# A change to a kernel

A Trainium2 kernel in Tile for eight cores. Each change is traced through the code before it is run; then its result is given, and at the end why.

## The inputs

From the reference program:

~~~python
kernel_name = 'mk_audio_tower_d1_tok_audfeat1024_r4_910d22'
~~~

The reference program's inputs, by name, type and shape, before any split over the cores:

~~~text
x: bfloat16 [32, 250, 256]
L0_tok_ln_gamma: bfloat16 [512]
L0_tok_ln_beta: bfloat16 [512]
L0_tok_W: bfloat16 [256, 512]
L0_tok_b: bfloat16 [256]
L0_attn_W_q: bfloat16 [256, 256]
L0_attn_W_k: bfloat16 [256, 256]
L0_attn_W_v: bfloat16 [256, 256]
L0_attn_b_q: bfloat16 [256]
L0_attn_b_k: bfloat16 [256]
L0_attn_b_v: bfloat16 [256]
L0_ffn_shared_up: bfloat16 [1024, 256]
L0_ffn_shared_gate: bfloat16 [1024, 256]
L0_ffn_shared_down: bfloat16 [256, 1024]
L0_ffn_routed_up: bfloat16 [7, 1024, 256]
L0_ffn_routed_gate: bfloat16 [7, 1024, 256]
L0_ffn_routed_down: bfloat16 [7, 256, 1024]
L0_ffn_router_w: bfloat16 [7, 256]
~~~

## The kernel

This version passes the check below.

~~~python
from concourse import bass, mybir
from concourse.dve_ops import TENSOR_TENSOR_REDUCE
from concourse.masks import make_identity
F32 = mybir.dt.float32
BF = mybir.dt.bfloat16
F16 = mybir.dt.float16
I32 = mybir.dt.int32
ACT = mybir.ActivationFunctionType
ALU = mybir.AluOpType
AX = mybir.AxisListType
CORES = ("core_a", "core_b", "hbm")
NB, T, D, FI, E, DFF = 4, 125, 256, 512, 7, 1024
TOK = NB * T
SL = 2 * TOK
GROUP = [list(range(8))]
GROUPS = [[7], [0, 1], [2, 3, 4], [5, 6]]
def input_shard_spec():
    return {
        "x": (CORES, None, None),
        "L0_ffn_shared_gate": (CORES, None),
        "L0_ffn_shared_up": (CORES, None),
        "L0_ffn_shared_down": (None, CORES),
        "L0_ffn_routed_gate": (None, CORES, None),
        "L0_ffn_routed_up": (None, CORES, None),
        "L0_ffn_routed_down": (None, None, CORES),
    }
def two(ap):
    return ap.rearrange("p (j t) -> p j t", j=2)
def kernel(tc, ins, outs):
    nc = tc.nc
    with (
        tc.sbuf_pool(name="const", bufs=1) as cp,
        tc.sbuf_pool(name="work", bufs=2) as wp,
        tc.psum_pool(name="psum", bufs=1) as pp,
    ):
        k = Kernel(tc, nc, ins, outs[0], cp, wp, pp)
        with tc.manual_schedule(engines={nc.tensor.engine, nc.scalar.engine, nc.vector.engine, nc.gpsimd.engine}):
            with tc.sbuf_pool(name="early", bufs=1) as ep:
                k.front(ep)
            with tc.sbuf_pool(name="late", bufs=1, reuse_waits="tile") as lp:
                k.ffn(lp)
class Kernel:
    def __init__(self, tc, nc, ins, out, cp, wp, pp):
        self.tc, self.nc, self.ins, self.out = tc, nc, ins, out
        self.cp, self.wp, self.pp = cp, wp, pp
    def bank(self, shape, dt, tag="g"):
        return self.pp.tile(shape, dt, name=tag, tag=tag, bufs=4 if tag == "g" else 2)
    def front(self, ep):
        nc, ins, cp, wp, tc = self.nc, self.ins, self.cp, self.wp, self.tc
        zero = ep.tile([128, 512], BF, name="zero")
        nc.vector.memset(zero[:], 0.0)
        xt = ep.tile([T, NB, FI], BF, name="xt")
        wtok = ep.tile([128, 2, FI], BF, name="wtok")
        for b in range(NB):
            nc.sync.dma_start(out=xt[:, b, :], in_=ins["x"][b].rearrange("(t r) c -> t (r c)", r=2))
        gb = cp.tile([8, 128], BF, name="gb")
        rows = cp.tile([16, 128], BF, name="rows")
        nc.scalar.dma_start(out=gb[0:4, :], in_=ins["L0_tok_ln_gamma"].rearrange("(c p) -> c p", p=128))
        nc.scalar.dma_start(out=gb[4:8, :], in_=ins["L0_tok_ln_beta"].rearrange("(c p) -> c p", p=128))
        nc.scalar.dma_start(out=wtok[:], in_=ins["L0_tok_W"].rearrange("(k p) f -> p k f", p=128))
        nc.scalar.preload_act_table_set("natural_log_exp_and_others")
        ident = self.ident = cp.tile([128, 128], BF, name="ident")
        make_identity(nc, ident[:])
        eps = cp.tile([128, 1], F32, name="eps")
        nc.gpsimd.memset(eps[:], 1e-5)
        ones = cp.tile([1, 128], BF, name="ones")
        nc.gpsimd.memset(ones[:], 1.0)
        btok = cp.tile([1, D], BF, name="btok")
        nc.gpsimd.dma_start(out=btok[:], in_=ins["L0_tok_b"].rearrange("(o d) -> o d", o=1))
        nc.gpsimd.dma_start(out=rows[0:2, :], in_=ins["L0_attn_b_q"].rearrange("(c p) -> c p", p=128))
        nc.gpsimd.dma_start(out=rows[2:16, :], in_=ins["L0_ffn_router_w"].rearrange("e (c p) -> (e c) p", p=128))
        bv = cp.tile([T, D], BF, name="bv")
        nc.gpsimd.dma_start(out=bv[:], in_=ins["L0_attn_b_v"].rearrange("(o d) -> o d", o=1).broadcast_to([T, D]))
        wq = ep.tile([128, 2, D], BF, name="wq")
        wk = ep.tile([128, 2, D], BF, name="wk")
        wv = ep.tile([128, 2, D], BF, name="wv")
        gn = ep.tile([128, 8, D], BF, name="gn")
        un = ep.tile([128, 8, D], BF, name="un")
        dn = ep.tile([128, 2, 8, 128], BF, name="dn")
        nc.sync.dma_start(out=gn[:, 7, :], in_=ins["L0_ffn_shared_gate"][:, :])
        nc.sync.dma_start(out=un[:, 7, :], in_=ins["L0_ffn_shared_up"][:, :])
        nc.sync.dma_start(out=dn[:, :, 7, :], in_=ins["L0_ffn_shared_down"].rearrange("(k p) f -> p k f", p=128))
        nc.sync.dma_start(out=wq[:], in_=ins["L0_attn_W_q"].rearrange("(k p) f -> p k f", p=128))
        nc.sync.dma_start(out=wk[:], in_=ins["L0_attn_W_k"].rearrange("(k p) f -> p k f", p=128))
        nc.sync.dma_start(out=wv[:], in_=ins["L0_attn_W_v"].rearrange("(k p) f -> p k f", p=128))
        for a, b in ((0, 2), (2, 7)):
            nc.sync.dma_start(out=gn[:, a:b, :], in_=ins["L0_ffn_routed_gate"][a:b].rearrange("e p h -> p e h"))
            nc.sync.dma_start(out=un[:, a:b, :], in_=ins["L0_ffn_routed_up"][a:b].rearrange("e p h -> p e h"))
            for k in range(2):
                nc.sync.dma_start(out=dn[:, k, a:b, :], in_=ins["L0_ffn_routed_down"][a:b, k * 128:(k + 1) * 128, :].rearrange("e p f -> p e f"))
        mine = self.mine = [ep.tile([128, len(g), 768], BF, name=f"mine{i}") for i, g in enumerate(GROUPS)]
        full = self.full = [cp.tile([128, 8, len(g), 768], BF, name=f"full{i}") for i, g in enumerate(GROUPS)]
        self.w = {e: full[i][:, :, j, :] for i, g in enumerate(GROUPS) for j, e in enumerate(g)}
        self.nw = 0
        def warm(n):
            junk = self.pp.tile([128, 512], F32, name="junk", tag=f"acc{self.nw % 2}")
            self.nw += 1
            for _ in range(n):
                nc.tensor.matmul(junk[:], zero[:, 0:128], zero[:], start=True, stop=True)
        halves = []
        def wtrans(e):
            i, j = next((i, g.index(e)) for i, g in enumerate(GROUPS) if e in g)
            p = self.pp.tile([128, 768], BF, name="wt", tag=f"acc{self.nw % 2}")
            self.nw += 1
            for k in range(2):
                nc.tensor.transpose(p[:, k * 128:(k + 1) * 128], gn[:, e, k * 128:(k + 1) * 128], ident[:])
            for k in range(2):
                nc.tensor.transpose(p[:, 256 + k * 128:256 + (k + 1) * 128], un[:, e, k * 128:(k + 1) * 128], ident[:])
            for k in range(2):
                nc.tensor.transpose(p[:, 512 + k * 128:512 + (k + 1) * 128], dn[:, k, e, :], ident[:])
            for h in range(2):
                halves.append(lambda h=h: nc.scalar.copy(mine[i][:, j, h * 384:(h + 1) * 384], p[:, h * 384:(h + 1) * 384]))
        def evac(n=1):
            for _ in range(n):
                halves.pop(0)()
        def stats(src, mv, j, name):
            st = wp.tile([T, 6], F32, name=name + "st")
            nc.vector.bn_stats(st[:], src)
            return lambda: nc.vector.bn_aggr(mv[:, j, :], st[:])
        def rsqrt(mv, name):
            r = wp.tile([T, 2], F32, name=name + "rs")
            nc.scalar.activation(r[:], mv[:, :, 1], ACT.Ln, bias=eps[0:T, :])
            nc.scalar.activation(r[:], r[:], ACT.Exp, scale=-0.5)
            return r
        def normalise(dst, src, mv, r, j):
            nc.vector.tensor_scalar(dst, src, mv[:, j, 0:1], r[:, j:j + 1], ALU.subtract, ALU.mult)
        h1 = self.h2 = cp.tile([T, NB, D], F32, name="h1")
        hnT = ep.tile([128, 2, TOK], BF, name="hnT")
        xn = [ep.tile([T, 2, FI], BF, name=f"xn{g}") for g in range(2)]
        hn = [x[:, :, 0:D] for x in xn]
        xnT = [ep.tile([128, 4, 2, T], BF, name=f"xnT{g}") for g in range(2)]
        mv1 = [wp.tile([T, 2, 2], F32, name=f"mv1{g}") for g in range(2)]
        mv2 = [wp.tile([T, 2, 2], F32, name=f"mv2{g}") for g in range(2)]
        mv3 = [wp.tile([T, 2, 2], F32, name=f"mv3{g}") for g in range(2)]
        wtT = ep.tile([128, 4, D], BF, name="wtT")
        wtg = ep.tile([128, 4, D], BF, name="wtg")
        colf = cp.tile([128, 4], F32, name="colf")
        colb = cp.tile([128, 4], BF, name="colb")
        brow = cp.tile([1, D], BF, name="brow")
        S = [slice(2 * g * T, (2 * g + 2) * T) for g in range(2)]
        B2 = [slice(2 * g, 2 * g + 2) for g in range(2)]
        def x_transpose(g, j):
            p = self.bank([128, 4, T + 1], BF)
            for c in range(4):
                nc.tensor.transpose(p[:, c, 0:T], xn[g][:, j, c * 128:(c + 1) * 128], ident[0:T, 0:T])
            return lambda: (nc.scalar.copy if j else nc.vector.tensor_copy)(xnT[g][:, :, j, :], p[:, :, 0:T])
        def project(g, j):
            q = self.bank([T, D], F32)
            for c in range(4):
                nc.tensor.matmul(q[:], xnT[g][:, c, j, :], wtg[:, c, :], start=(c == 0), stop=False)
            nc.tensor.matmul(q[:], ones[:, 0:T], brow[:], start=False, stop=True)
            return lambda: nc.scalar.activation(h1[:, 2 * g + j, :], q[:], ACT.Relu)
        def hn_transpose(g):
            p = self.bank([128, 2, 2, T + 1], BF)
            for c in range(2):
                for j in range(2):
                    nc.tensor.transpose(p[:, c, j, 0:T], hn[g][:, j, c * 128:(c + 1) * 128], ident[0:T, 0:T])
            nc.vector.tensor_copy(hnT[:, :, S[g]].rearrange("p c (j t) -> p c j t", j=2), p[:, :, :, 0:T])
        qT = ep.tile([128, 2, TOK], BF, name="qT")
        kT = ep.tile([128, 2, TOK], BF, name="kT")
        bqs = cp.tile([128, 2], BF, name="bqs")
        rwt = cp.tile([128, 14], BF, name="rwt")
        self.rw = rwt[:].rearrange("p (e c) -> p c e", c=2)
        vt = ep.tile([T, NB, D], BF, name="vt")
        pe = ep.tile([T, NB, T], BF, name="pe")
        peT = ep.tile([T, NB, T], BF, name="peT")
        nmax = cp.tile([T, NB], F32, name="nmax")
        rinv = cp.tile([T, NB], F32, name="rinv")
        onec = cp.tile([128, 1], BF, name="onec")
        nc.gpsimd.memset(onec[:], 1.0)
        hn3 = self.hn3 = cp.tile([T, NB, D], F16, name="hn3")
        hn3T = self.hn3T = cp.tile([128, 2, TOK], BF, name="hn3T")
        ident16 = self.ident16 = cp.tile([128, 128], F16, name="ident16")
        nc.gpsimd.tensor_copy(ident16[:], ident[:])
        def qk(g):
            pk = self.bank([128, 2, 2 * T], F32)
            pq = self.bank([128, 2, 2 * T], F32)
            for p, w in ((pk, wk), (pq, wq)):
                for m in range(2):
                    for k in range(2):
                        nc.tensor.matmul(p[:, m, :], w[:, k, m * 128:(m + 1) * 128], hnT[:, k, S[g]], start=(k == 0), stop=(k == 1))
            nc.scalar.copy(kT[:, :, S[g]], pk[:])
            return lambda: nc.vector.tensor_scalar(qT[:, :, S[g]], pq[:], 0.0625, None, ALU.mult)
        def values(g):
            p = self.bank([T, 2, D], F32, "m")
            for j in range(2):
                b = 2 * g + j
                for k in range(2):
                    nc.tensor.matmul(p[:, j, :], hnT[:, k, b * T:(b + 1) * T], wv[:, k, :], start=(k == 0), stop=(k == 1))
            return lambda: nc.scalar.copy(vt[:, B2[g], :], p[:])
        def scores(g):
            sp = self.bank([T, 2, T], F32)
            for j in range(2):
                b = 2 * g + j
                kb = slice(b * T, (b + 1) * T)
                for k in range(2):
                    nc.tensor.matmul(sp[:, j, :], bqs[:, k:k + 1].broadcast_to([128, T]), kT[:, k, kb], start=(k == 0), stop=False)
                for k in range(2):
                    nc.tensor.matmul(sp[:, j, :], qT[:, k, kb], kT[:, k, kb], start=False, stop=(k == 1))
            return sp
        def rowmax(g, sp):
            nc.vector.tensor_reduce(nmax[:, B2[g]], sp[:], axis=AX.X, op=ALU.max, negate=True)
            for j in range(2):
                b = 2 * g + j
                nc.scalar.activation(pe[:, b, :], sp[:, j, :], ACT.Exp, bias=nmax[:, b:b + 1])
        def probs(g):
            p = self.bank([T, 2, T + 1], BF)
            for j in range(2):
                nc.tensor.transpose(p[:, j, 0:T], pe[:, 2 * g + j, :], ident[0:T, 0:T])
            nc.vector.tensor_copy(peT[:, B2[g], :], p[:, :, 0:T])
        def attend(g):
            z = self.bank([T, 2], F32, "m")
            p = self.bank([T, 2, D], F32)
            for j in range(2):
                nc.tensor.matmul(z[:, j:j + 1], peT[:, 2 * g + j, :], onec[0:T, :], start=True, stop=True)
            for j in range(2):
                b = 2 * g + j
                nc.tensor.matmul(p[:, j, :], peT[:, b, :], vt[:, b, :], start=True, stop=True)
            nc.vector.reciprocal(rinv[:, B2[g]], z[:])
            for j in range(2):
                b = 2 * g + j
                nc.vector.scalar_tensor_tensor(h1[:, b, :], p[:, j, :], rinv[:, b:b + 1], h1[:, b, :], ALU.mult, ALU.add)
        def stats3(g):
            fs = [stats(h1[:, 2 * g + j, :], mv3[g], j, "c") for j in range(2)]
            for f in fs:
                f()
            return rsqrt(mv3[g], "c")
        def ln3(g, r):
            for j in range(2):
                b = 2 * g + j
                normalise(hn3[:, b, :], h1[:, b, :], mv3[g], r, j)
        def hn3_transpose(g):
            p = self.bank([128, 2, 2, T + 1], F16)
            for j in range(2):
                for c in range(2):
                    nc.tensor.transpose(p[:, c, j, 0:T], hn3[:, 2 * g + j, c * 128:(c + 1) * 128], ident16[0:T, 0:T])
            nc.vector.tensor_copy(hn3T[:, :, S[g]].rearrange("p c (j t) -> p c j t", j=2), p[:, :, :, 0:T])
        gather = tc.collective(replica_groups=GROUP, shared_outs=[f[:] for f in full], sems=len(GROUPS))
        cc = gather.__enter__()
        def send(i):
            cc.remote_dma_broadcast_einops(full[i][:], mine[i][:], remote_sem=cc.sems[i], repeat="R p e f -> S p R e f")
        warm(8)
        rp = self.bank([128, 8], BF, "m")
        nc.tensor.transpose(rp[:], gb[:], ident[0:8, 0:8])
        a0 = stats(xt[:, 0, :], mv1[0], 0, "a")
        a1 = stats(xt[:, 1, :], mv1[0], 1, "a")
        a0()
        a1()
        r = rsqrt(mv1[0], "a")
        a0 = stats(xt[:, 2, :], mv1[1], 0, "a")
        nc.vector.tensor_copy(colf[:], rp[:, 0:4])
        nc.vector.tensor_copy(colb[:], rp[:, 4:8])
        for j in range(2):
            normalise(xn[0][:, j, :], xt[:, j, :], mv1[0], r, j)
        a0()
        for h in range(2):
            p = self.bank([128, 2, D], BF)
            for c in range(2):
                for k in range(2):
                    nc.tensor.transpose(p[:, c, k * 128:(k + 1) * 128], wtok[:, k, (2 * h + c) * 128:(2 * h + c + 1) * 128], ident[:])
            nc.scalar.copy(wtT[:, 2 * h:2 * h + 2, :], p[:])
        a1 = stats(xt[:, 3, :], mv1[1], 1, "a")
        a1()
        t0 = x_transpose(0, 0)
        t1 = x_transpose(0, 1)
        warm(2)
        for c in range(4):
            (nc.vector if c % 2 else nc.gpsimd).tensor_scalar(wtg[:, c, :], wtT[:, c, :], colf[:, c:c + 1], None, ALU.mult)
        t0()
        r = rsqrt(mv1[1], "a")
        t1()
        for j in range(2):
            normalise(xn[1][:, j, :], xt[:, 2 + j, :], mv1[1], r, j)
        bp = self.bank([1, D], F32, "m")
        nc.tensor.matmul(bp[:], ones[:, 0:1], btok[:], start=True, stop=False)
        for c in range(4):
            nc.tensor.matmul(bp[:], colb[:, c:c + 1], wtT[:, c, :], start=False, stop=(c == 3))
        nc.scalar.copy(brow[:], bp[:])
        u0 = project(0, 0)
        u1 = project(0, 1)
        t0 = x_transpose(1, 0)
        t1 = x_transpose(1, 1)
        u0()
        t0()
        u1()
        t1()
        a0 = stats(h1[:, 0, :], mv2[0], 0, "b")
        a1 = stats(h1[:, 1, :], mv2[0], 1, "b")
        a0()
        a1()
        wtrans(7)
        u0 = project(1, 0)
        u1 = project(1, 1)
        r = rsqrt(mv2[0], "b")
        u0()
        u1()
        for j in range(2):
            normalise(hn[0][:, j, :], h1[:, j, :], mv2[0], r, j)
        a0 = stats(h1[:, 2, :], mv2[1], 0, "b")
        a1 = stats(h1[:, 3, :], mv2[1], 1, "b")
        a0()
        a1()
        evac(2)
        send(0)
        wtrans(0)
        rp = self.bank([128, 16], BF, "m")
        nc.tensor.transpose(rp[:], rows[:], ident[0:16, 0:16])
        hn_transpose(0)
        nc.vector.tensor_scalar(bqs[:], rp[:, 0:2], 0.0625, None, ALU.mult)
        nc.vector.tensor_copy(rwt[:], rp[:, 2:16])
        r = rsqrt(mv2[1], "b")
        for j in range(2):
            normalise(hn[1][:, j, :], h1[:, 2 + j, :], mv2[1], r, j)
        evac(1)
        q0 = qk(0)
        q0()
        v0 = values(0)
        hn_transpose(1)
        v0()
        wtrans(1)
        for b in range(NB):
            nc.gpsimd.tensor_add(h1[:, b, :], h1[:, b, :], bv[:])
        sp0 = scores(0)
        rowmax(0, sp0)
        q1 = qk(1)
        q1()
        v1 = values(1)
        evac(1)
        probs(0)
        evac(1)
        sp1 = scores(1)
        rowmax(1, sp1)
        v1()
        evac(1)
        send(1)
        wtrans(2)
        attend(0)
        evac(1)
        wtrans(3)
        probs(1)
        r0 = stats3(0)
        evac(1)
        attend(1)
        wtrans(4)
        evac(1)
        ln3(0, r0)
        r1 = stats3(1)
        evac(1)
        nc.scalar.preload_act_table_set("silu_and_others")
        hn3_transpose(0)
        wtrans(5)
        ln3(1, r1)
        evac(2)
        hn3_transpose(1)
        evac(2)
        self.router()
        wtrans(6)
        evac(2)
        send(2)
        send(3)
        for i in range(len(GROUPS)):
            cc.wait_inc(cc.sems[i], 16, acquire=[full[i][:]])
        gather.__exit__(None, None, None)
    def router(self):
        nc, cp = self.nc, self.cp
        lp = self.bank([T, NB, E], F32, "m")
        for b in range(NB):
            for k in range(2):
                nc.tensor.matmul(lp[:, b, :], self.hn3T[:, k, b * T:(b + 1) * T], self.rw[:, k, :], start=(k == 0), stop=(k == 1))
        iot = cp.tile([T, 2, NB, E], F32, name="iot")
        nc.gpsimd.iota(iot[:], pattern=[[0, 2], [0, NB], [1, E]], base=0, channel_multiplier=0, allow_small_or_imprecise_dtypes=True)
        lg = cp.tile([T, NB, 8], F32, name="lg")
        nc.gpsimd.memset(lg[:, :, E:], -3.0e38)
        nc.vector.tensor_copy(lg[:, :, 0:E], lp[:])
        mx = cp.tile([T, NB, 8], F32, name="mx")
        ix = cp.tile([T, NB, 8], mybir.dt.uint32, name="ix")
        for b in range(NB):
            nc.vector.max(mx[:, b, :], lg[:, b, :])
        for b in range(NB):
            nc.vector.max_index(ix[:, b, :], mx[:, b, :], lg[:, b, :])
        top = ix[:, :, 0:2].rearrange("p b i -> p i b").unsqueeze(3).broadcast_to([T, 2, NB, E])
        oh = self.oh = cp.tile([T, 2, NB, E], F32, name="oh")
        lt = cp.tile([T, 2, NB, E], F32, name="lt")
        mk = self.mk = cp.tile([T, NB, E], BF, name="mk")
        cm = self.cm = cp.tile([T, NB, E], BF, name="cm")
        nc.vector.tensor_tensor(oh[:], iot[:], top, ALU.is_equal)
        nc.vector.tensor_tensor(lt[:], iot[:], top, ALU.is_gt)
        nc.vector.tensor_tensor(mk[:], oh[:, 0], oh[:, 1], ALU.add)
        nc.vector.tensor_tensor(cm[:], lt[:, 0], lt[:, 1], ALU.add)
        ld = self.ld = cp.tile([T, NB, E], F32, name="ld")
        nc.vector.tensor_tensor(ld[:], lg[:, :, 0:E], mx[:, :, 0:1].broadcast_to([T, NB, E]), ALU.subtract)
        self.th = cp.tile([T, NB, E], F32, name="th")
    def slots_pe(self):
        nc = self.nc
        mk, cm = self.mk, self.cm
        sl = self.sl = self.bank([T, NB, E], F32, "m")
        nc.tensor.matmul(sl[:], self.upper[0:T, 0:T], mk[:], start=True, stop=False)
        for b in range(3):
            nc.tensor.matmul(sl[:, b + 1:, :], self.allone[0:T, 0:T], mk[:, b:b + 1, :].broadcast_to([T, 3 - b, E]), start=False, stop=False, skip_group_check=True)
        for b in range(NB):
            nc.tensor.matmul(sl[:], self.allone[0:T, 0:T], cm[:, b:b + 1, :].broadcast_to([T, NB, E]), start=False, stop=(b == 3))
        cn = self.cn = self.bank([T, 2, E], F32, "m")
        for i, src in enumerate((mk, cm)):
            for b in range(NB):
                nc.tensor.matmul(cn[:, i, :], self.allone[0:T, 0:T], src[:, b, :], start=(b == 0), stop=(b == 3))
    def ffn(self, lp):
        tc, nc, cp, wp, pp = self.tc, self.nc, self.cp, self.wp, self.pp
        allone = self.allone = cp.tile([128, 128], BF, name="allone")
        nc.gpsimd.memset(allone[:], 1.0)
        upper = self.upper = cp.tile([128, 128], BF, name="upper")
        nc.gpsimd.affine_select(upper[:], allone[:], pattern=[[1, 128]], compare_op=ALU.is_gt, fill=0.0, base=0, channel_multiplier=-1)
        slots16 = cp.tile([T, SL], F16, name="slots16")
        nc.gpsimd.iota(slots16[:], pattern=[[1, SL]], base=0, channel_multiplier=0, allow_small_or_imprecise_dtypes=True)
        slotid = cp.tile([T, 8], F32, name="slotid")
        nc.gpsimd.iota(slotid[:], pattern=[[T, 8]], base=0, channel_multiplier=1, allow_small_or_imprecise_dtypes=True)
        xg = cp.tile([128, 2, SL + TOK], BF, name="xg")
        nc.gpsimd.memset(xg[:, :, SL:], 0.0)
        yt = [cp.tile([128, 2, TOK], BF, name=f"yt{i}") for i in range(2)]
        for t in yt:
            nc.gpsimd.memset(t[:], 0.0)
        acc = [pp.tile([T, 2, D], F32, name=f"acc{g}", tag=f"acc{g}") for g in range(2)]
        P = cp.tile([T, NB, SL], F16, name="P")
        s12 = cp.tile([T, 2, NB], F32, name="s12")
        cnt = cp.tile([1, 2, 8], I32, name="cnt")
        rng = cp.tile([T, 2, E], F32, name="rng")
        hbufs = [cp.tile([128, 8, TOK], BF, name="hs0"), lp.tile([128, 8, TOK], BF, name="hs1")]
        def slots_dve():
            nc.vector.memset(cnt[:], 1)
            tmp = cp.tile([T, 2, NB, E], F32, name="tmp")
            nc.vector.tensor_tensor(tmp[:], self.oh[:], self.sl[:].unsqueeze(1).broadcast_to([T, 2, NB, E]), ALU.mult)
            nc.vector.reduce_sum(s12[:], tmp[:], axis=AX.X)
            nc.vector.tensor_scalar(cnt[:, 0, 0:E], self.cn[0:1, 0, :], 1.0, None, ALU.max)
            nc.vector.tensor_copy(cnt[:, 1, 0:E], self.cn[0:1, 1, :])
            nc.vector.tensor_copy(rng[:, 0, :], self.cn[:, 1, :])
            nc.vector.tensor_tensor(rng[:, 1, :], self.cn[:, 0, :], rng[:, 0, :], ALU.add)
        pq = [wp.tile([T, TOK], F16, name=f"pq{i}", bufs=1) for i in range(2)]
        def build_p(h, b):
            c = slice(h * TOK, (h + 1) * TOK)
            q = pq[b % 2]
            nc.vector.tensor_scalar(q[:], slots16[:, c], s12[:, 0, b:b + 1], None, ALU.is_equal)
            nc.vector.tensor_scalar(P[:, b, c], slots16[:, c], s12[:, 1, b:b + 1], None, ALU.is_equal)
            if b % 2:
                for x in (b - 1, b):
                    nc.vector.tensor_tensor(P[:, x, c], P[:, x, c], pq[x % 2][:], ALU.add)
        def dispatch(h):
            for d in range(2):
                p = next_bank([128, TOK], F32) if h else self.bank([128, TOK], F32, "m")
                for b in range(NB):
                    nc.tensor.matmul(p[:], self.hn3[:, b, d * 128:(d + 1) * 128], P[:, b, h * TOK:(h + 1) * TOK], start=(b == 0), stop=(b == 3))
                nc.scalar.copy(xg[:, d, h * TOK:(h + 1) * TOK], p[:])
        ring = []
        def next_bank(shape, dt):
            ring.append(0)
            i = (len(ring) - 1) % 6
            return self.bank(shape, dt) if i < 4 or self.last else pp.tile(shape, dt, name="ga", tag=f"acc{i - 4}")
        self.last = False
        w = self.w[7]
        hs = hbufs[0]
        def sgate(r):
            g = self.bank([128, TOK], F32)
            u = self.bank([128, TOK], F32)
            for k in range(2):
                nc.tensor.matmul(g[:], w[:, r, k * 128:(k + 1) * 128], self.hn3T[:, k, :], start=(k == 0), stop=(k == 1))
            for k in range(2):
                nc.tensor.matmul(u[:], w[:, r, 256 + k * 128:256 + (k + 1) * 128], self.hn3T[:, k, :], start=(k == 0), stop=(k == 1))
            s = wp.tile([128, TOK], BF, name="s")
            v = wp.tile([128, TOK], BF, name="v")
            nc.scalar.activation(s[:], g[:], ACT.Silu)
            nc.scalar.copy(v[:], u[:])
            nc.vector.tensor_tensor(hs[:, r, :], s[:], v[:], ALU.mult)
        def sdown(r):
            for b in range(NB):
                nc.tensor.matmul(acc[b // 2][:, b % 2, :], hs[:, r, b * T:(b + 1) * T], w[:, r, 512:768],
                                 start=(r == 0 and b % 2 == 0), stop=(r == 7), skip_group_check=True)
        why = "counts and offsets of a 500-token top-2 dispatch, clamped to at least 1 when written"
        def load_regs(eng, row, lo, hi):
            return nc.values_load_multi_w_load_instructions(
                cnt[0:1, row, :], engines=[eng.engine], min_val=lo, max_val=hi, skip_runtime_bounds_check_because=why)[1]
        def widths(eng):
            ns = load_regs(eng, 0, 1, TOK)
            for i in range(0, 8, 4):
                eng.move_shape([eng.shape_register(e) for e in range(i, i + 4)], [[(1, ns[e]), (1, 1), (1, 1), (1, 1)] for e in range(i, i + 4)])
        pieces = [(h, b) for h in range(2) for b in range(NB)]
        for r in range(8):
            sgate(r)
            if r == 0:
                nc.scalar.activation(self.th[:], self.ld[:], ACT.Tanh, scale=0.5)
            if r == 1:
                self.slots_pe()
                slots_dve()
            if 1 <= r < 7:
                build_p(*pieces.pop(0))
            if r == 4:
                widths(nc.tensor)
            if r == 5:
                widths(nc.scalar)
            if r == 6:
                dispatch(0)
            if r == 7:
                widths(nc.vector)
                offv = load_regs(nc.vector, 1, 0, SL)
            if r >= 2:
                sdown(r - 2)
        def dyn(eng, e, ap):
            return ap.shape_from_register(eng.shape_register(e))
        W = cp.tile([T, NB, E], F16, name="W")
        ws = cp.tile([T, 8], F32, name="ws")
        em = cp.tile([T, 8, E], F32, name="em")
        def weight_ops():
            v = nc.vector
            ex = cp.tile([T, NB, E], F32, name="ex")
            den = cp.tile([T, NB, E], F32, name="den")
            zs = cp.tile([T, NB], F32, name="zs")
            ts = cp.tile([T, NB], F32, name="ts")
            em2 = cp.tile([T, 8, E], F32, name="em2")
            sid = slotid[:].unsqueeze(2).broadcast_to([T, 8, E])
            return [
                lambda: v.tensor_scalar(den[:], self.th[:], -1.0, 1.0, ALU.mult, ALU.add),
                lambda: v.reciprocal(den[:], den[:]),
                lambda: v.scalar_tensor_tensor(ex[:], self.th[:], 1.0, den[:], ALU.add, ALU.mult),
                lambda: v.reduce_sum(zs[:], ex[:], axis=AX.X),
                lambda: v.tensor_tensor(ex[:], ex[:], self.mk[:], ALU.mult),
                lambda: v.reduce_sum(ts[:], ex[:], axis=AX.X),
                lambda: v.scalar_tensor_tensor(ts[:], zs[:], 1e-9, ts[:], ALU.mult, ALU.add),
                lambda: v.reciprocal(ts[:], ts[:]),
                lambda: v.tensor_tensor(W[:], ex[:], ts[:].unsqueeze(2).broadcast_to([T, NB, E]), ALU.mult),
                lambda: v.tensor_tensor(em[:], sid, rng[:, 0:1, :].broadcast_to([T, 8, E]), ALU.is_ge),
                lambda: v.tensor_tensor(em2[:], sid, rng[:, 1:2, :].broadcast_to([T, 8, E]), ALU.is_lt),
                lambda: v.tensor_tensor(em[:], em[:], em2[:], ALU.mult),
            ]
        def block(s):
            p = next_bank([T, TOK + E], F32)
            for b in range(NB):
                one = P[:, b, s * T:(s + 1) * T]
                nc.tensor.matmul(p[:, b * T:(b + 1) * T], one, self.ident16[0:T, 0:T], start=True, stop=True, skip_group_check=True)
            for b in range(NB):
                one = P[:, b, s * T:(s + 1) * T]
                nc.tensor.matmul(p[:, TOK:], one, W[:, b, :], start=(b == 0), stop=(b == 3), skip_group_check=True)
            nc.scalar.copy(cs[:, s, :], p[:, 0:TOK])
            wops.append(lambda: nc.vector.tensor_tensor(em[:, s, :], p[:, TOK:], em[:, s, :], ALU.mult))
            if s == 7:
                wops.append(lambda: nc.vector.reduce_sum(ws[:], em[:], axis=AX.X))
        ya = lp.tile([128, 2, SL + TOK], BF, name="ya")
        ys = lp.tile([T, 8, D], BF, name="ys")
        cs = lp.tile([T, 8, TOK], BF, name="cs")
        xes, hss, ms = {}, {}, {}
        def fetch(e):
            xes[e] = wp.tile([128, 2, TOK], BF, name="xe")
            nc.vector.tensor_copy(xes[e][:], xg[:, :, 0:TOK] if e == 0 else xg[:, :, bass.ds(offv[e], TOK)])
        def rgate(e, r):
            pe = lambda ap: dyn(nc.tensor, e, ap)
            w, x = self.w[e], xes[e]
            if r == 0:
                hss[e] = hbufs[(e + 1) % 2]
            g = next_bank([128, TOK], F32)
            u = next_bank([128, TOK], F32)
            for k in range(2):
                nc.tensor.matmul(pe(g[:]), w[:, r, k * 128:(k + 1) * 128], pe(x[:, k, :]), start=(k == 0), stop=(k == 1))
            for k in range(2):
                nc.tensor.matmul(pe(u[:]), w[:, r, 256 + k * 128:256 + (k + 1) * 128], pe(x[:, k, :]), start=(k == 0), stop=(k == 1))
            s = wp.tile([128, TOK], BF, name="s")
            nc.scalar.activation(dyn(nc.scalar, e, s[:]), dyn(nc.scalar, e, g[:]), ACT.Silu)
            dv = lambda ap: dyn(nc.vector, e, ap)
            nc.vector.custom_op(TENSOR_TENSOR_REDUCE, out=dv(hss[e][:, r, :]), in0=dv(u[:]), in1=dv(s[:]), s0=0.0, s1=1.0)
        def rdown(e, r):
            pe = lambda ap: dyn(nc.tensor, e, ap)
            w = self.w[e]
            if r == 0:
                ms[e] = [self.bank([128, TOK], F32, "m") for c in range(2)]
            for c in range(2):
                nc.tensor.matmul(pe(ms[e][c][:]), w[:, r, 512 + c * 128:512 + (c + 1) * 128], pe(hss[e][:, r, :]), start=(r == 0), stop=(r == 7))
            if r == 7:
                y = yt[e % 2]
                for c in range(2):
                    nc.scalar.activation(dyn(nc.scalar, e, y[:, c, :]), dyn(nc.scalar, e, ms[e][c][:]), ACT.Copy)
                nc.vector.tensor_copy(ya[:, :, bass.ds(offv[e], TOK)], y[:])
        def slots_major(s):
            p = self.bank([T, D], BF)
            for c in range(2):
                nc.tensor.transpose(p[:, c * 128:(c + 1) * 128], ya[:, c, s * T:(s + 1) * T], self.ident[:])
            if s % 2:
                nc.vector.tensor_scalar(ys[:, s, :], p[:], ws[:, s:s + 1], None, ALU.mult)
            else:
                nc.scalar.activation(ys[:, s, :], p[:], ACT.Copy, scale=ws[:, s:s + 1])
        pending = []
        wops = weight_ops()
        when = [(2, 1), (2, 4), (2, 7), (3, 2), (3, 5), (4, 1), (4, 4), (4, 7)]
        fetch(0)
        sdown(6)
        for e in range(E):
            self.last = e == E - 1
            for r in range(8):
                rgate(e, r)
                if (e, r) == (0, 0):
                    sdown(7)
                if e == 0 and r < 2:
                    g = slice(2 * r, 2 * r + 2)
                    nc.vector.tensor_tensor(self.h2[:, g, :], acc[r][:], self.h2[:, g, :], ALU.add)
                if e == 0 and r in (2, 3):
                    build_p(*pieces.pop(0))
                if (e, r) == (0, 5):
                    dispatch(1)
                if (e, r) == (0, 7):
                    fetch(1)
                if r == 2 and 1 <= e < E - 1:
                    fetch(e + 1)
                if wops and e:
                    wops.pop(0)()
                if (e, r) in when:
                    block(when.index((e, r)))
                if e == 6 and r >= 4:
                    slots_major(r - 4)
                pending.append((e, r))
                while len(pending) > (3 if pending[0][1] == 0 else 2):
                    rdown(*pending.pop(0))
        for x in pending:
            rdown(*x)
        def add_block(b, s):
            nc.tensor.matmul(acc[b // 2][:, b % 2, :], cs[:, s, b * T:(b + 1) * T], ys[:, s, :], start=(s == 0 and b % 2 == 0), stop=(s == 7), skip_group_check=True)
        acc = [pp.tile([T, 2, D], F32, name=f"sum{g}", tag=f"acc{g}") for g in range(2)]
        for s in range(4):
            for b in range(NB):
                add_block(b, s)
        for s in range(4, 8):
            slots_major(s)
        fin = [lp.tile([T, 2, D], BF, name=f"fin{g}") for g in range(2)]
        allf = [lp.tile([T, 8, 2, D], BF, name=f"allf{g}") for g in range(2)]
        for g in range(2):
            for s in range(4, 8):
                for j in range(2):
                    add_block(2 * g + j, s)
            nc.vector.tensor_tensor(fin[g][:], acc[g][:], self.h2[:, 2 * g:2 * g + 2, :], ALU.add)
        with tc.collective(replica_groups=GROUP, shared_outs=[a[:] for a in allf], sems=2) as cc:
            for g in range(2):
                cc.remote_dma_broadcast_einops(allf[g][:], fin[g][:], remote_sem=cc.sems[g], repeat="R p b f -> S p R b f")
            for g in range(2):
                cc.wait_inc(cc.sems[g], 16, acquire=[allf[g][:]])
        o = self.out.rearrange("(r g b) t d -> g t r b d", r=8, g=2)
        for g in range(2):
            for r in range(8):
                (nc.sync if r % 2 else nc.scalar).dma_start(out=o[g][:, r], in_=allf[g][:, r])
~~~

## The check

Each version is built for the chip and then run in the instruction-level simulator with its race detector on. The run must end, and the outputs must be finite and agree with the reference within bounds. A version can fail by a data race, a semaphore race, a deadlock, NaN or inf, wrong values, a read of memory that it has not written, or a refusal by the build. The simulator fills memory that was never written with NaN and refuses most reads of bytes that still belong to an earlier tile. Tile gives a tile its slot at its first write; tiles of one tag take their slots in the order in which the code first writes them, while other ready work may be reordered; a deadlock over slots is found when the kernel is built.

## Change 1, to the kernel above

~~~diff
--- before.py
+++ after.py
@@ -451,8 +451,8 @@
         ring = []
         def next_bank(shape, dt):
             ring.append(0)
-            i = (len(ring) - 1) % 6
-            return self.bank(shape, dt) if i < 4 or self.last else pp.tile(shape, dt, name="ga", tag=f"acc{i - 4}")
+            i = (len(ring) + 1) % 6
+            return self.bank(shape, dt) if len(ring) <= 10 or i < 4 or self.last else pp.tile(shape, dt, name="ga", tag=f"acc{i - 4}")
         self.last = False
         w = self.w[7]
         hs = hbufs[0]
@@ -488,17 +488,17 @@
             if r == 1:
                 self.slots_pe()
                 slots_dve()
-            if 1 <= r < 7:
+            if r >= 1:
                 build_p(*pieces.pop(0))
+            if r == 3:
+                widths(nc.tensor)
             if r == 4:
-                widths(nc.tensor)
+                widths(nc.scalar)
             if r == 5:
-                widths(nc.scalar)
+                widths(nc.vector)
+                offv = load_regs(nc.vector, 1, 0, SL)
             if r == 6:
                 dispatch(0)
-            if r == 7:
-                widths(nc.vector)
-                offv = load_regs(nc.vector, 1, 0, SL)
             if r >= 2:
                 sdown(r - 2)
         def dyn(eng, e, ap):
@@ -536,7 +536,7 @@
             for b in range(NB):
                 one = P[:, b, s * T:(s + 1) * T]
                 nc.tensor.matmul(p[:, TOK:], one, W[:, b, :], start=(b == 0), stop=(b == 3), skip_group_check=True)
-            nc.scalar.copy(cs[:, s, :], p[:, 0:TOK])
+            later.append(lambda: nc.scalar.copy(cs[:, s, :], p[:, 0:TOK]))
             wops.append(lambda: nc.vector.tensor_tensor(em[:, s, :], p[:, TOK:], em[:, s, :], ALU.mult))
             if s == 7:
                 wops.append(lambda: nc.vector.reduce_sum(ws[:], em[:], axis=AX.X))
@@ -573,7 +573,7 @@
                 y = yt[e % 2]
                 for c in range(2):
                     nc.scalar.activation(dyn(nc.scalar, e, y[:, c, :]), dyn(nc.scalar, e, ms[e][c][:]), ACT.Copy)
-                nc.vector.tensor_copy(ya[:, :, bass.ds(offv[e], TOK)], y[:])
+                later.append(lambda: nc.vector.tensor_copy(ya[:, :, bass.ds(offv[e], TOK)], y[:]))
         def slots_major(s):
             p = self.bank([T, D], BF)
             for c in range(2):
@@ -582,7 +582,8 @@
                 nc.vector.tensor_scalar(ys[:, s, :], p[:], ws[:, s:s + 1], None, ALU.mult)
             else:
                 nc.scalar.activation(ys[:, s, :], p[:], ACT.Copy, scale=ws[:, s:s + 1])
-        pending = []
+        pending, later = [], []
+        sh = lp.tile([T, NB, D], F32, name="sh")
         wops = weight_ops()
         when = [(2, 1), (2, 4), (2, 7), (3, 2), (3, 5), (4, 1), (4, 4), (4, 7)]
         fetch(0)
@@ -591,16 +592,19 @@
             self.last = e == E - 1
             for r in range(8):
                 rgate(e, r)
+                while later:
+                    later.pop(0)()
                 if (e, r) == (0, 0):
                     sdown(7)
                 if e == 0 and r < 2:
                     g = slice(2 * r, 2 * r + 2)
-                    nc.vector.tensor_tensor(self.h2[:, g, :], acc[r][:], self.h2[:, g, :], ALU.add)
-                if e == 0 and r in (2, 3):
+                    nc.scalar.copy(sh[:, g, :], acc[r][:])
+                    nc.gpsimd.tensor_tensor(self.h2[:, g, :], sh[:, g, :], self.h2[:, g, :], ALU.add)
+                if (e, r) == (0, 1):
                     build_p(*pieces.pop(0))
-                if (e, r) == (0, 5):
+                if (e, r) == (0, 4):
                     dispatch(1)
-                if (e, r) == (0, 7):
+                if (e, r) == (0, 6):
                     fetch(1)
                 if r == 2 and 1 <= e < E - 1:
                     fetch(e + 1)
@@ -615,6 +619,7 @@
                     rdown(*pending.pop(0))
         for x in pending:
             rdown(*x)
+        later.pop(0)()
         def add_block(b, s):
             nc.tensor.matmul(acc[b // 2][:, b % 2, :], cs[:, s, b * T:(b + 1) * T], ys[:, s, :], start=(s == 0 and b % 2 == 0), stop=(s == 7), skip_group_check=True)
         acc = [pp.tile([T, 2, D], F32, name=f"sum{g}", tag=f"acc{g}") for g in range(2)]
~~~

### Trace

1. The diff, in order.
 - `next_bank`: phase becomes `(len(ring) + 1) % 6`, and the first ten calls are forced to tag `g`. Tags `g` (4 banks), `acc0`, `acc1`.
 - Shared-expert loop: `build_p` also at r=7; `widths` and `offv` move up one or two trips. Touches `P`, `cnt`, shape registers.
 - `block`: the copy of `p[:, 0:TOK]` to `cs` is deferred through `later`.
 - `rdown`: the `ya` copy is deferred through `later`.
 - New list `later`, new tile `sh` [T, 4, 256] F32 in `lp`.
 - Expert loop: `later` drained after `rgate`; the `acc` evacuation becomes a scalar copy plus a gpsimd add; one `build_p` at (0,1), `dispatch(1)` at (0,4), `fetch(1)` at (0,6).
 - After the loop, one `later.pop(0)()`.

2. Shared loop. `pieces` has 8 entries. Trips r=1..7 pop seven, (0,1) pops the eighth. `dispatch(0)` at r=6 needs the h=0 pieces, popped at r=1..4. `dispatch(1)` at (0,4) needs all of h=1, the last popped at (0,1). `cnt` is written by `slots_dve` at r=1, before the register loads at r=3, 4, 5. `offv` is set at r=5 and first used by `fetch(1)`. This part closes.

3. Evacuation. `nc.scalar.copy(sh[:, g, :], acc[r][:])` reads PSUM from ScalarE, which is legal. The gpsimd add has `sh` and `h2` in SBUF only, so the PSUM ban on GpSimd is respected. `sh` is written before it is read, slice by slice. `h2` is next read for `fin`, a tracked dependency. `acc[0]` is complete after `sdown(7)` at (0,0).

4. Space for `sh`: 4*256*4 = 4096 bytes. The late pool holds about 8000 + 6000 + 4096 + 8000 + 2048 + 16384 + 4096 = 48.6 KB. The early pool, whose bytes the late pool follows, sums to roughly 53 KB (`mine` alone 12288, `gn`, `un`, `dn` 12288). The late side therefore stays under a peak already present. Closed.

5. `later` at its ends. `rdown(e,7)` appends one `ya` copy, run after the next `rgate`. In the last drain `rdown(6,7)` appends the only remaining entry, popped once. The closures bind local `p`, `s`, `e`, `y`. The `ya` writes keep their order 0..6. `slots_major(0..3)` at (6,4) and later follows the copy of expert 5, which is done by about (6,2). Closed.

6. Bank numbering. Call numbers of `next_bank` (value of `len(ring)`):
 - e=0: sixteen from `rgate`, two from `dispatch(1)`: 18. Calls 1..10 cover r=0..4 and use `g`. Calls 11, 12 are the dispatch, i = 0, 1. Calls 13, 14 (r=5) have i = 2, 3. Calls 15, 16 (r=6) have i = 4, 5, so `acc0`, `acc1`, after the evacuations at r=0 and r=1. No clash with the accumulators.
 - e=1: calls 19..34.
 - e=2: r=0 takes 35, 36; r=1 takes 37, 38; then `block(0)` at (2,1) takes 39.
 - r=2 takes 40, 41; r=3 takes 42, 43; r=4 takes 44, 45.

7. Does any tile hold a one-buffer tag past its next use? `block(0)` has two readers of its `p`: the deferred `cs` copy, run at (2,2), and the `em` product put on `wops`. The `wops` list starts with twelve entries (den, reciprocal, ex, zs, ex by mk, ts, ts fused, reciprocal, W, em, em2, em product). `if wops and e: wops.pop(0)()` takes one per trip from (1,0): eight in e=1, the 9th (`W`) at (2,0), the 10th at (2,1), 11th at (2,2), 12th at (2,3). The entry of `block(0)` is the 13th, at (2,4), after `rgate(2,4)`.

8. Which bank has call 39? New phase: (39+1) % 6 = 4, tag `acc0`. Call 45, the `u` of `rgate(2,4)`: (45+1) % 6 = 4, `acc0` again. So the matmul that first writes `u` needs the only `acc0` slot, still held by `block(0)`'s `p` until the 13th entry has read `p[:, TOK:]`.

9. Can that reader run first? VectorE is in `manual_schedule(engines={... nc.vector.engine ...})`, so its instructions keep the written order. In that order `custom_op(... in0=dv(u[:]) ...)` of (2,4) stands before the 13th entry. The custom op waits for `u`'s matmuls, those wait for the `acc0` slot, and the slot waits for the 13th entry, which queues behind the custom op. The cycle closes: TensorE to VectorE to TensorE.

10. The count is checked against the earlier code: call 39 there had (39-1) % 6 = 2, a `g` bank among four. With `p` holding one, calls 40, 43, 44, 45 (i = 3, 0, 1, 2) share the other three, and by call 45 the slot of call 40 is free since (2,2). No cycle existed. The total of 18 calls in e=0 is the same in both versions, so the phase shift of two alone moves `block(0)` onto `acc0`.

11. Later blocks: `block(1)` is call 46 at (2,4), and its entry is popped at (2,5), within two further calls. From there each block's entry goes out at the next trip, so only the first block lags by three trips.

12. Weighing. Steps 2 to 5 leave nothing open. Step 9 is a slot cycle fixed by the written order on the two engines, not by timing, and a slot deadlock is found when the kernel is built, before any value exists. The forecast is a deadlock over the `acc0` slot at `rgate(2,4)`.

Verdict before the run: it deadlocks (chance of passing: 6 in 100).

### Result

The version deadlocked.

~~~text
concourse.bass_interp.DeadlockException: Deadlock detected!
Tile ga_1175 (needed by I-1178, InstMatmult from kernel.py::560) is waiting for a slot of tag 'acc0' of pool 'psum' (bufs=1); all of that tag's slots are held by ga_1131.
If the tiles on a line above must be live at the same time, raise bufs= for their tag or give some of them another tag.
Core 0, ins I-1179, InstMatmult from kernel.py::560 deadlocked waiting for instruction I-1178, InstMatmult from kernel.py::560 to start in instruction I-1179
Core 0, ins I-1182, InstCustomDveAnt from kernel.py::564 deadlocked waiting for instruction I-1179, InstMatmult from kernel.py::560 to complete in instruction I-1182
Core 0, ins I-1183, InstTensorTensor from kernel.py::540 deadlocked waiting for instruction I-1182, InstCustomDveAnt from kernel.py::564 to start in instruction I-1183
Core 0, ins I-1185, InstMatmult from kernel.py::535 deadlocked waiting for instruction I-1179, InstMatmult from kernel.py::560 to start in instruction I-1185
Core 0, ins I-1186, InstMatmult from kernel.py::535 deadlocked waiting for instruction I-1185, InstMatmult from kernel.py::535 to start in instruction I-1186
Core 0, ins I-1187, InstMatmult from kernel.py::535 deadlocked waiting for instruction I-1185, InstMatmult from kernel.py::535 to start in instruction I-1187
Core 0, ins I-1188, InstMatmult from kernel.py::535 deadlocked waiting for instruction I-1186, InstMatmult fro
~~~

## Trying a fix

Steps 7 to 9 found this fault. `ga_1131` is `block(0)`'s `p`, call 39, and `ga_1175` is the `u` of `rgate(2,4)`, call 45. I-1178 and I-1179 are its matmuls, I-1182 is the custom op, and I-1183 is the product that would free `acc0`. A repair must place that product before `rgate(2,4)`.

~~~diff
--- before.py
+++ after.py
@@ -609,5 +609,5 @@
                 if r == 2 and 1 <= e < E - 1:
                     fetch(e + 1)
-                if wops and e:
+                if wops and (e or r == 7):
                     wops.pop(0)()
                 if (e, r) in when:
~~~

One entry leaves at (0,7), eight in e=1 and four at (2,0) to (2,3), so the 13th, the product of `block(0)`, precedes `rgate(2,4)` on VectorE. `W` is ready at (1,7). Blocks 1 to 7 keep their pops one trip later, and none of their next two calls returns to a held single slot. The early entry needs only `th`, written in the shared loop. The remaining risk is a race hidden behind the deadlock. Chance of passing: 88 in 100.

The patched version passed the check.

The run confirms that the shifted pops remove the cycle; the patched version was not run on a chip. The patch cures the fault and keeps the new phase, giving up only the later place of the weight operations on VectorE. It has no trip to spare: one more entry before `block(0)`'s would restore the cycle. "A repair must place that product before `rgate(2,4)`" is too strong: a bank of tag `g` for the tile, or a later first block, would also break the cycle.

## Why change 1 failed

The rule comes from the message and from `manual_schedule`: where an engine keeps the written order, the reader that must free a slot may not stand on its engine behind an instruction that waits, directly or through another engine, for the tile that needs that slot. Here the tag has one slot, so the next tile of the tag needs it. Before the change, `block(0)` drew from tag `g`, whose other three slots served the `g` calls (40, 43, 44, 45) that came before its product.

On a chip. The build stops while the instructions are being ordered, so no program exists and nothing reaches a chip.

The trace in hindsight. The forecast was right. Steps 7 to 9 decided it: the place of the product in `wops`, the two calls on one slot, and the fixed vector order. The call numbers, the pop positions and the old phase in step 10 recount correctly.

One step is false in a number. Step 4 says the early pool "sums to roughly 53 KB"; the printed tiles add to 57,056 bytes. Its late sum, 48,624 bytes, is right, so its conclusion stands.

The patched version keeps `sh`, the scalar and gpsimd evacuation and the new phase, so what steps 3, 4 and 6 conclude about them is borne out in the simulator only.

To carry over. When a bank rotation's phase or call count changes, number the calls and find, for each tile whose reader is queued on a separate list, whether that reader stands on its engine before every instruction that depends on the tile that takes over its slot. A tag with one slot reaches that point at its very next tile.
